# A change to a kernel

A Trainium2 kernel in Tile for eight cores. Each change is traced through the code before it is run; then its result is given, and at the end why.

## The inputs

From the reference program:

~~~python
kernel_name = 'mk_conv_preact_d2_conv_nchw192_b24503'
~~~

The reference program's inputs, by name, type and shape, before any split over the cores:

~~~text
x: bfloat16 [8, 192, 64, 64]
L0_conv_w1: bfloat16 [24, 192]
L0_conv_b1: bfloat16 [24]
L0_conv_a1: bfloat16 [1]
L0_conv_w2: bfloat16 [24, 192]
L0_conv_b2: bfloat16 [24]
L0_conv_a2: bfloat16 [1]
L0_conv_wa: bfloat16 [192, 192]
L0_conv_ba: bfloat16 [192]
L0_conv_aa: bfloat16 [1]
L1_conv_m0: bfloat16 [192, 3, 1]
L1_conv_m1: bfloat16 [192, 3, 3]
L1_conv_m2: bfloat16 [192, 3, 3]
L1_conv_m3: bfloat16 [192, 1, 3]
L1_conv_b0: bfloat16 [192, 3, 1]
L1_conv_b1: bfloat16 [192, 3, 1]
L1_conv_b2: bfloat16 [192, 3, 1]
L1_conv_b3: bfloat16 [192, 1, 1]
L1_conv_f0: bfloat16 [192, 3, 1]
L1_conv_f1: bfloat16 [192, 3, 1]
L1_conv_f2: bfloat16 [192, 3, 1]
~~~

## The kernel

This version passes the check below. Parts that the changes do not touch are left out, as marked.

~~~python
from contextlib import ExitStack
import ml_dtypes
import numpy as np
import concourse.bass as bass
from concourse import mybir
BF = mybir.dt.bfloat16
F = mybir.dt.float32
I32 = mybir.dt.int32
AF = mybir.ActivationFunctionType
ALU = mybir.AluOpType
AX = mybir.AxisListType
ENG = mybir.EngineType
NSET = 9
UNITS = [(0, k) for k in range(8)] + [(4 + i, 0) for i in range(4)] + [(t, k) for t in range(1, 4) for k in range(8)] + [(8, 7)]
NU = len(UNITS)
PACK = [(u // 3, u % 3) for u in range(30)] + [(10 + u // 2, u % 2) for u in range(7)]
NPACK = 14
NDR = 7
GSC = 1.0 / (6.0 * 4096)
GN1 = (3072.0, 2560.0)
SAFE = 3600.0
def input_shard_spec():
    return {"x": (("core_a", "core_b", "hbm"), None, None, None)}
def _chan(t, r):
    c = r % 42
    if t < 4:
        return 42 * t + c
    if t < 8:
        return 168 + 6 * (t - 4) + c % 6
    return 168 + c if c < 24 else None
SEL = []
for _t in range(NSET):
    for _h in range(2):
        if any(_chan(_t, r) is not None and _chan(_t, r) // 96 == _h for r in range(42)):
            SEL.append((_t, _h))
def _consts():
    p96 = np.arange(96)
    g96 = (p96[:, None] // 6 == p96[None, :] // 6).astype(np.float32) / (6.0 * 4096)
    r = np.arange(126)
    mask = (r[:, None] % 42 == np.arange(42)[None, :]).astype(np.float32)
# ... lines 41 to 60 left out
def kernel(tc, ins, outs):
    nc = tc.nc
    out = outs[0]
    v, s, g, te, sy = nc.vector, nc.scalar, nc.gpsimd, nc.tensor, nc.sync
# ... lines 65 to 71 left out
    with ExitStack() as top:
        cp = top.enter_context(tc.sbuf_pool(name="const", bufs=1))
        dp = top.enter_context(tc.tile_pool(name="dram", bufs=1, space=bass.MemoryType.DRAM))
        C = cp.tile([128, big.shape[1]], F, name="C")
        SL = cp.tile([96, len(SEL), 126], BF, name="SL")
        m3 = cp.tile([96, 2, 2, 3], BF, name="m3")
        mr = cp.tile([96, 2, 2], F, name="mr")
        wz = cp.tile([128, 512], BF, name="wz")
        v.memset(wz[:], 0.0)
        IB = cp.tile([128, 132], BF, name="IB")
        identb, selb = IB[:, 0:128], IB[:, 128:132]
        XR = cp.tile([126, 4, 4096], BF, name="XR")
        XS = cp.tile([126, 5, 512], BF, name="XS")
        x2pack = cp.tile([126, NPACK, 512], BF, name="x2pack")
        RW = cp.tile([126, NSET, 16], F, name="RW")
        WX = cp.tile([128, 2, NSET, 126], BF, name="WX")
        W1 = cp.tile([126, NSET, 126], BF, name="W1")
        W2 = cp.tile([128, NSET, 126], BF, name="W2")
        W3 = cp.tile([128, 2, NSET, 210], BF, name="W3")
        st2 = cp.tile([96, 2, 7, 6], F, name="st2")
        sa2 = cp.tile([96, 2, 2, 2], F, name="sa2")
        wk = top.enter_context(tc.sbuf_pool(name="l1w", bufs=2))
        xhs = [cp.tile([128, 512], BF, name=f"xh{i}") for i in range(3)]
        u1s = [cp.tile([128, 2, 512], BF, name=f"u1{i}") for i in range(4)]
        mv2 = cp.tile([96, 2, 2], F, name="mv2")
        me2 = cp.tile([96, 2, 2], F, name="me2")
        gm2 = cp.tile([126, NSET, 2], F, name="gm2")
        va2 = cp.tile([126, NSET], F, name="va2")
        rs2 = cp.tile([126, NSET], F, name="rs2")
        nm2 = cp.tile([126, NSET], F, name="nm2")
        sz = cp.tile([126, NSET], F, name="sz")
        bz = cp.tile([126, 2, NSET], F, name="bz")
        s.preload_act_table_set("natural_log_exp_and_others")
        x2d = dp.tile([192, 4096], BF, name="x2d")
        mhalf = cp.tile([128, NSET], F, name="mhalf")
# ... lines 107 to 111 left out
        with ExitStack() as att:
            ap = att.enter_context(tc.sbuf_pool(name="att", bufs=1))
            X = ap.tile([97, 2, 4096], BF, name="X")
            Q = ap.tile([128, 4096], BF, name="Q")
            K = ap.tile([128, 1024], BF, name="K")
            V = ap.tile([128, 32, 193], BF, name="V")
            def warm(dst, n):
                for _ in range(n):
                    te.matmul(dst, wz[:, 0 : dst.shape[0]], wz[:], start=True, stop=True)
            xh = x.rearrange("(h p) n -> p h n", p=96)
            w1n = ap.tile([64, 192], BF, name="w1n")
            wan = ap.tile([96, 2, 192], BF, name="wan")
            al = ap.tile([128, 3], BF, name="al")
            W = ap.tile([97, 2, 256], BF, name="W")
# ... lines 126 to 140 left out
            for i, nm in enumerate(("a1", "a2", "aa")):
                g.dma_start(out=al[:, i : i + 1], in_=ins["L0_conv_" + nm][:].unsqueeze(0).to_broadcast([128, 1]))
            R = ap.tile([96, 2, 43], BF, name="R")
            st1 = ap.tile([96, 2, 6, 6], F, name="st1")
            mv1 = ap.tile([96, 2, 2], F, name="mv1")
            sa1 = ap.tile([96, 3, 2], F, name="sa1")
            alf = ap.tile([128, 3], F, name="alf")
            var1 = ap.tile([96, 2], F, name="var1")
            rs1 = ap.tile([96, 2], F, name="rs1")
            nmp = ap.tile([96, 2, 2, 97], BF, name="nmp")
            nm1 = ap.tile([96, 2], F, name="nm1")
            g.memset(nmp[:], 0.0)
            sp = ap.tile([96, 2, 24], F, name="sp")
            e1 = ap.tile([96, 2, 24], F, name="e1")
            tf = ap.tile([96, 2, 9], F, name="tf")
            bb = ap.tile([96, 2, 10], F, name="bb")
            Yq = ap.tile([128, 1024], BF, name="Yq")
            Yr = ap.tile([128, 1024], BF, name="Yr")
            flag = ap.tile([1, 1], I32, name="flag")
            g.memset(V[:, :, 192:193], 1.0)
            sp_ = att.enter_context(tc.psum_pool(name="sps", bufs=3))
            mb = att.enter_context(tc.sbuf_pool(name="mb", bufs=2))
            with ExitStack() as pro:
                pp = pro.enter_context(tc.psum_pool(name="pro", bufs=1))
                pw = pro.enter_context(tc.sbuf_pool(name="prow", bufs=1))
                rl = pro.enter_context(tc.sbuf_pool(name="rl", bufs=1))
                jk = pw.tile([96, 1024], BF, name="jk")
                Y32 = pw.tile([128, 1024], F, name="Y32")
                SQ = pw.tile([128, 2, 1024], BF, name="SQ")
                ks = pw.tile([128, 2], F, name="ks")
                km = pw.tile([128, 1], F, name="km")
                nmx = pw.tile([128, 2], F, name="nmx")
                mx2 = pw.tile([1, 2], F, name="mx2")
                pro.enter_context(tc.manual_schedule(engines={ENG.PE, ENG.Activation, ENG.DVE, ENG.Pool}))
                scr = pp.tile([128, 512], F, name="scr", tag="scr")
                for t_ in xhs:
                    v.memset(t_[96:128], 1.0)
                warm(scr[:], 24)
                for i, (h, a, b) in enumerate(((0, 1024, 2048), (1, 1024, 2048), (1, 3584, 4096))):
                    s.activation(jk[:, 0 : b - a], X[0:96, h, a:b], AF.Identity, accum_out=sa1[:, i, 0:1])
# ... lines 181 to 191 left out
                for h in range(2):
                    pt = sp_.tile([96, 256], BF, name="pt", tag="S")
# ... lines 194 to 198 left out
                gs = pp.tile([96, 2, 2], F, name="gs", tag="small")
# ... lines 200 to 212 left out
                v.tensor_tensor(out=nmp[:, :, 1, 96], in0=nm1[:], in1=nmp[:, :, 0, 96], op=ALU.subtract)
                v.tensor_scalar(out=W[0:96, 0, :], in0=pts[0][:], scalar1=rs1[:, 0:1], scalar2=None, op0=ALU.mult)
                s.activation(W[0:96, 1, :], pts[1][:], AF.Identity, scale=rs1[:, 1:2])
                def qkmm(ps, c, h, b):
                    for a in range(4):
                        o0 = 1024 * a + 512 * b
                        te.matmul(ps[32 * a : 32 * a + 32, :], W[:, h, c : c + 32], X[:, h, o0 : o0 + 512], start=h == 0, stop=h == 1, skip_group_check=True)
                def qkstt(r, ps, d, dst, **kw):
                    v.scalar_tensor_tensor(out=dst, in0=r, scalar=alf[:, d : d + 1], in1=ps, op0=ALU.mult, op1=ALU.add, **kw)
                def vmm(i, pool, tag):
                    pv = pool.tile([128, 2, 512], F, name="pv", tag=tag)
                    for b in range(4):
                        m = 8 * b + i
                        dst = pv[:, b // 2, 192 * (b % 2) : 192 * (b % 2) + 192]
                        for h in range(2):
                            te.matmul(dst, X[:, h, 128 * m : 128 * m + 128], W[:, h, 64:256], start=(h == 0 and b % 2 == 0), stop=h == 1, skip_group_check=True)
                    return pv
                def vout(i, pv, pool):
                    src = pv[:, :, 0:384]
                    r = pool.tile([128, 768], F, name="rv", tag="rv")
                    rv = r[:].rearrange("p (a c) -> p a c", a=2)
                    s.activation(rv, src, AF.Relu, scale=-1.0)
                    v.scalar_tensor_tensor(
                        out=V[:, 4 * i : 4 * i + 4, 0:192].rearrange("p (a b) c -> p a b c", a=2),
                        in0=rv.rearrange("p a (b c) -> p a b c", b=2), scalar=alf[:, 2:3],
                        in1=src.rearrange("p a (b c) -> p a b c", b=2), op0=ALU.mult, op1=ALU.add,
                    )
                US = {}
                def vst(i, pv):
                    src = pv[:, :, 0:384]
                    US[i] = [mb.tile([128, 768], F, name="us", tag=f"us{n}", bufs=3) for n in range(2)]
                    s.activation(US[i][0][:].rearrange("p (a c) -> p a c", a=2), src, AF.Relu, scale=-1.0)
                    s.copy(out=US[i][1][:].rearrange("p (a c) -> p a c", a=2), in_=src)
                def vfin(i):
                    r, u = US[i]
                    v.scalar_tensor_tensor(
                        out=V[:, 4 * i : 4 * i + 4, 0:192], in0=r[:].rearrange("p (a c) -> p a c", a=4), scalar=alf[:, 2:3],
                        in1=u[:].rearrange("p (a c) -> p a c", a=4), op0=ALU.mult, op1=ALU.add,
                    )
                kp = [sp_.tile([128, 512], F, name="kp", tag="S") for _ in range(2)]
                qp = sp_.tile([128, 2, 512], F, name="qp", tag="S")
                kr = [rl.tile([128, 512], F, name="kr", tag=f"kr{b}") for b in range(2)]
                qr = rl.tile([128, 2, 512], F, name="qr", tag="qr")
                pbv = pp.tile([97, 256], F, name="pbv", tag="small")
# ... lines 257 to 266 left out
                pk = pp.tile([128, 1], F, name="pk", tag="small")
# ... lines 268 to 291 left out
                pn = pp.tile([128, 2, 8, 4], F, name="pn", tag="small")
# ... lines 293 to 298 left out
                pf = pp.tile([1, 2, 128], F, name="pf", tag="small")
# ... lines 300 to 314 left out
            with tc.If(unsafe > 0):
                with ExitStack() as sl:
                    lp = sl.enter_context(tc.sbuf_pool(name="slow", bufs=1))
                    lq = sl.enter_context(tc.psum_pool(name="slowp", bufs=1))
                    Km = lp.tile([128, 4, 1024], BF, name="Km")
                    mcol = lp.tile([128, 1], F, name="mcol")
                    hb = lp.tile([128, 2], BF, name="hb")
                    Z = lp.tile([128, 128], BF, name="Z")
                    m8 = lp.tile([128, 8], F, name="m8")
                    for a in range(4):
                        v.tensor_scalar(out=Km[:, a, :], in0=K[:], scalar1=C[:, 394 + a : 395 + a], scalar2=None, op0=ALU.mult)
                    v.memset(Z[:], 0.0)
                    zr = Z[:].rearrange("p (a b) -> p a b", a=4)
                    with tc.For_i(0, 32) as i:
                        cols = bass.ds(i * 128, 128)
                        for j in range(8):
                            ps = lq.tile([128, 512], F, name="ps", tag=f"ps{j % 2}")
                            te.matmul(ps[:], Q[:, cols], Km[:, j // 2, 512 * (j % 2) : 512 * (j % 2) + 512], start=True, stop=True)
                            v.tensor_reduce(out=m8[:, j : j + 1], in_=ps[:], axis=AX.X, op=ALU.max)
                        v.tensor_reduce(out=mcol[:], in_=m8[:], axis=AX.X, op=ALU.max, negate=True)
                        v.tensor_copy(out=hb[:, 0:1], in_=mcol[:])
                        v.tensor_tensor(out=hb[:, 1:2], in0=mcol[:], in1=hb[:, 0:1], op=ALU.subtract)
                        v.tensor_copy(out=zr[:, :, 24:26], in_=hb[:].unsqueeze(1).to_broadcast([128, 4, 2]))
                        pt = lq.tile([128, 128], F, name="pt", tag="ps0")
                        te.matmul(pt[:], Z[:], identb[:], start=True, stop=True)
                        v.tensor_tensor(out=Q[:, cols], in0=pt[:], in1=Q[:, cols], op=ALU.add)
            with ExitStack() as loop:
                accp = loop.enter_context(tc.psum_pool(name="accp", bufs=1))
                pbuf = loop.enter_context(tc.sbuf_pool(name="pbuf", bufs=6))
                nbatch = 64
                Pt = {}
                acc = {}
                ON = {}
                def qk(b):
                    nb = b // 8
                    St = [sp_.tile([128, 2, 512], F, name="S", tag="S") for _ in range(2)]
                    for i in range(4):
                        te.matmul(
                            St[i // 2][:, i % 2, :],
                            K[32 * i : 32 * i + 32, 128 * (b % 8) : 128 * (b % 8) + 128],
                            Q[32 * i : 32 * i + 32, 512 * nb : 512 * nb + 512],
                            start=True, stop=True,
                        )
                    for i in range(2):
                        P = pbuf.tile([128, 2, 512], BF, name="P", tag="P")
                        s.activation(P[:], St[i][:], AF.Exp)
                        Pt[b, i] = P
                def newacc(nb):
                    acc[nb] = [accp.tile([128, 512], F, name=f"acc{i}", tag=f"acc{i}") for i in range(2)]
                    ON[nb] = mb.tile([128, 4, 192], BF, name="on")
                def pvm(b):
                    nb, m0 = b // 8, (b % 8) * 4
                    if m0 == 0 and nb > 0:
                        newacc(nb)
                    for pr in range(2):
                        for i in range(4):
                            m = m0 + i
                            for n in range(2):
                                te.matmul(
                                    acc[nb][pr][:, 193 * n : 193 * n + 193],
                                    Pt[b, i // 2][:, i % 2, 256 * pr + 128 * n : 256 * pr + 128 * n + 128],
                                    V[:, m, :],
                                    start=(m == 0 and n == 0), stop=m == 31, skip_group_check=True,
                                )
                        if b % 8 == 7:
                            rec = mb.tile([128, 2], F, name="rec", tag=f"rec{pr}")
                            a2 = acc[nb][pr][:, 0:386].rearrange("p (a b) -> p a b", a=2)
                            v.reciprocal(out=rec[:], in_=a2[:, :, 192])
                            v.tensor_tensor(
                                out=ON[nb][:, 2 * pr : 2 * pr + 2, :], in0=a2[:, :, 0:192],
                                in1=rec[:].unsqueeze(2).to_broadcast([128, 2, 192]), op=ALU.mult,
                            )
                def tr(nb, prs=(0, 1)):
                    T = sp_.tile([128, 2, 512], F, name="T", tag="S")
                    n0, n1 = 2 * prs[0], 2 * prs[-1] + 2
                    for n in range(n0, n1):
                        for h in range(2):
                            te.matmul(T[0:96, h, 128 * n : 128 * n + 128], ON[nb][:, n, 96 * h : 96 * h + 96], identb[:], start=n == n0, stop=n == n1 - 1, skip_group_check=True)
                    c0, c1 = 128 * n0, 128 * n1
                    sls = [X[0:96, h, 512 * nb + c0 : 512 * nb + c1] for h in range(2)]
                    if nb < 7:
                        for h in range(2):
                            v.tensor_tensor(out=sls[h], in0=T[0:96, h, c0:c1], in1=sls[h], op=ALU.add)
                        for h in range(2):
                            v.bn_stats(out=st2[:, h, nb, :], in_=sls[h])
                        return
                    return T, sls
                def res7(T, sls, pr, h):
                    c0 = 256 * pr
                    v.scalar_tensor_tensor(out=sls[h], in0=T[0:96, h, c0 : c0 + 256], scalar=1.0, in1=sls[h], op0=ALU.mult, op1=ALU.add, accum_out=sa2[:, h, pr, 0:1])
                    jk2 = mb.tile([96, 256], BF, name="jk2")
                    s.activation(jk2[:], sls[h], AF.Square, accum_out=sa2[:, h, pr, 1:2])
                def spread(nb):
                    cols = slice(512 * nb, 512 * nb + 512)
                    sy.dma_start(out=x2d[:, cols].rearrange("(h p) n -> p h n", p=96), in_=X[0:96, :, cols])
                    for j in range(3):
                        sy.dma_start(out=XR[42 * j : 42 * j + 42, :, cols], in_=x2d[0:168, cols].rearrange("(t p) n -> p t n", p=42))
                        if nb < 7:
                            r0 = 42 * j + 6 * nb
                            sy.dma_start(out=XS[r0 : r0 + 6, 0:4, :], in_=x2d[168:192, cols].rearrange("(t p) n -> p t n", p=6))
                        else:
                            sy.dma_start(out=XS[42 * j : 42 * j + 24, 4, :], in_=x2d[168:192, cols])
                TB = ap.tile([96, 2, 3, 16], F, name="TB")
                BT = ap.tile([96, 2, 10], F, name="BT")
                BH = ap.tile([96, 2, 20], BF, name="BH")
                tab = dp.tile([192, 3, 16], F, name="tab")
                btab = dp.tile([20, 192], BF, name="btab")
                def pload():
                    col = 0
                    with nc.allow_non_contiguous_dma(reason="small parameter rows"):
                        for nm, wd in (("m0", 3), ("m1", 9), ("m2", 9), ("m3", 3), ("f0", 3), ("f1", 3), ("f2", 3), ("b0", 3), ("b1", 3), ("b2", 3), ("b3", 1)):
                            sy.dma_start(out=R[:, :, col : col + wd], in_=ins["L1_conv_" + nm].rearrange("(h p) a b -> p h (a b)", p=96))
                            col += wd
                    sy.dma_start(out=SL[:].rearrange("p a b -> p (a b)"), in_=sdram[:, :])
                def trans():
                    v.scalar_tensor_tensor(out=e1[:], in0=R[:, :, 0:24], scalar=-1.0, in1=R[:, :, 0:24], op0=ALU.mult, op1=ALU.min)
                    v.tensor_scalar(out=tf[:], in0=R[:, :, 24:33], scalar1=40.0, scalar2=-40.0, op0=ALU.min, op1=ALU.max)
                    s.activation(e1[:], e1[:], AF.Exp)
                    s.activation(tf[:], tf[:], AF.Exp, scale=2.0)
                    s.activation(e1[:], e1[:], AF.Ln, bias=1.0)
                def params():
# ... lines 436 to 440 left out
                    tmp = ap.tile([96, 2, 3, 3], F, name="tmp")
                    r3 = ap.tile([96, 2, 3], F, name="r3")
                    r1 = ap.tile([96, 2, 1], F, name="r1")
                    s0 = sp[:, :, 0:3]
                    b0, b1, b2, b3 = bb[:, :, 0:3], bb[:, :, 3:6], bb[:, :, 6:9], bb[:, :, 9:10]
                    def tt(o_, a, b, op):
                        v.tensor_tensor(out=o_, in0=a, in1=b, op=op)
# ... lines 448 to 489 left out
                def biases():
                    T = sp_.tile([20, 2, 1024], BF, name="TB2", tag="S")
                    for h in range(2):
                        te.transpose(T[:, h, 0:96], BH[:, h, :], identb[:96, :96])
                    bs = ap.tile([20, 2, 96], BF, name="bs")
# ... lines 495 to 512 left out
                def weights():
                    mk = mask42.unsqueeze(1).to_broadcast([126, NSET, 42])
                    col = lambda c: RW[:, :, c : c + 1].to_broadcast([126, NSET, 42])
                    for i in range(3):
                        c0 = 42 * i
                        for sd in range(2):
                            g.tensor_tensor(out=WX[0:126, sd, :, c0 : c0 + 42], in0=mk, in1=col(i), op=ALU.mult)
                        g.tensor_tensor(out=W1[:, :, c0 : c0 + 42], in0=mk, in1=col(3 + i), op=ALU.mult)
                        g.tensor_tensor(out=W2[0:126, :, c0 : c0 + 42], in0=mk, in1=col(6 + i), op=ALU.mult)
                    for i in range(2):
                        g.tensor_tensor(out=W3[0:126, i, :, 84:126], in0=mk, in1=col(9 + i), op=ALU.mult)
                def gn2(a, b):
                    v.tensor_tensor(out=va2[:, a:b], in0=gm2[:, a:b, 0], in1=gm2[:, a:b, 0], op=ALU.mult)
                    v.tensor_tensor(out=va2[:, a:b], in0=gm2[:, a:b, 1], in1=va2[:, a:b], op=ALU.subtract)
                    v.tensor_scalar(out=va2[:, a:b], in0=va2[:, a:b], scalar1=0.0, scalar2=1e-5, op0=ALU.max, op1=ALU.add)
                    g.tensor_tensor(out=rs2[:, a:b], in0=va2[:, a:b], in1=mhalf[:126, a:b], op=ALU.pow)
                def gn2b(a, b):
                    v.scalar_tensor_tensor(out=nm2[:, a:b], in0=gm2[:, a:b, 0], scalar=-1.0, in1=rs2[:, a:b], op0=ALU.mult, op1=ALU.mult)
                    v.tensor_tensor(out=sz[:, a:b], in0=RW[:, a:b, 11], in1=rs2[:, a:b], op=ALU.mult)
                    if b == a + 1:
                        v.scalar_tensor_tensor(out=bz[:, :, a], in0=RW[:, a, 11:12].to_broadcast([126, 2]), scalar=nm2[:, a:b], in1=RW[:, a, 12:14], op0=ALU.mult, op1=ALU.add)
                        return
                    for i in range(2):
                        v.tensor_tensor(out=bz[:, i, a:b], in0=RW[:, a:b, 11], in1=nm2[:, a:b], op=ALU.mult)
                    for i in range(2):
                        v.tensor_tensor(out=bz[:, i, a:b], in0=bz[:, i, a:b], in1=RW[:, a:b, 12 + i], op=ALU.add)
                with tc.manual_schedule(engines={ENG.PE, ENG.Activation, ENG.DVE, ENG.Pool}):
                    LAG = 1
                    newacc(0)
                    for b in range(nbatch + LAG):
                        if b < nbatch:
                            qk(b)
                        else:
                            s.preload_act_table_set("sigmoid_and_others")
                        if b == 0:
                            warm(acc[0][0][:], 8)
                            vout(2, pvs[2], mb)
                            vfin(1)
                        if b == 3:
                            pload()
                        if b >= LAG:
                            d = b - LAG
                            pvm(d)
                            if d >= 8 and d % 8 == 1:
                                tr(d // 8 - 1)
                                spread(d // 8 - 1)
                            if d == 58:
# ... lines 560 to 563 left out
                                v.tensor_tensor(out=me2[:, :, 1], in0=me2[:, :, 1], in1=mv2[:, :, 1], op=ALU.add)
                                v.tensor_scalar(out=me2[:], in0=me2[:], scalar1=3584.0, scalar2=None, op0=ALU.mult)
                        if 1 <= b < 6:
                            vout(b + 2, vmm(b + 2, sp_, "S"), mb)
                        if b == 0:
                            v.tensor_copy(out=Yr[:], in_=Yq[:])
# ... lines 570 to 578 left out
                        if b == 20:
                            weights()
                    Ts = [tr(7, (pr,)) for pr in range(2)]
                    gs2 = sp_.tile([126, 2, 512], F, name="gs2", tag="S")
                    te.matmul(gs2[:, 0, 0:2], C[:96, 398:524], me2[:, 0, :], start=True, stop=False)
                    for pr in range(2):
                        res7(*Ts[pr], pr, 0)
                        te.matmul(gs2[:, 0, 0:2], C[:96, 398:524], sa2[:, 0, pr, :], start=False, stop=pr == 1)
                    v.tensor_copy(out=gm2[:, 0, :], in_=gs2[:, 0, 0:2])
                    gn2(0, 1)
                    for pr in range(2):
                        res7(*Ts[pr], pr, 1)
                    gn2b(0, 1)
                    spread(7)
        with ExitStack() as l1:
            wf = l1.enter_context(tc.sbuf_pool(name="l1f", bufs=2))
            p1 = l1.enter_context(tc.psum_pool(name="p1", bufs=2))
            p2 = l1.enter_context(tc.psum_pool(name="p2", bufs=1))
            p3 = l1.enter_context(tc.psum_pool(name="p3", bufs=1))
            def gn2split():
                for pr in range(2):
                    v.tensor_tensor(out=me2[:], in0=me2[:], in1=sa2[:, :, pr, :], op=ALU.add)
                v.tensor_copy(out=m3[:, :, :, 0], in_=me2[:])
                v.tensor_tensor(out=mr[:], in0=me2[:], in1=m3[:, :, :, 0], op=ALU.subtract)
                v.tensor_copy(out=m3[:, :, :, 1], in_=mr[:])
                v.tensor_tensor(out=m3[:, :, :, 2], in0=mr[:], in1=m3[:, :, :, 1], op=ALU.subtract)
            def gn2mm():
                gs2 = p3.tile([126, NSET, 6], F, name="gs2", tag="P3")
                for n, (t, h) in enumerate(SEL):
                    if t > 0:
                        same = [i for i, (t_, _) in enumerate(SEL) if t_ == t]
                        te.matmul(gs2[:, t, :], SL[:, n, :], m3[:, h].rearrange("p a b -> p (a b)"), start=n == same[0], stop=n == same[-1], skip_group_check=True)
                v.tensor_reduce(out=gm2[:, 1:NSET, :], in_=gs2[:, 1:NSET, :].rearrange("p t (a b) -> p t a b", a=2), axis=AX.X, op=ALU.add)
                v.tensor_scalar(out=gm2[:, 1:NSET, :], in0=gm2[:, 1:NSET, :], scalar1=GSC, scalar2=None, op0=ALU.mult)
            for u, (t, k) in enumerate(UNITS):
# ... lines 614 to 623 left out
            recv = [
                dp.tile([8, 126, 512], BF, name=f"recv{p}") if p < NDR else wf.tile([126, 8, 512], BF, name=f"recv{p}", bufs=1)
# ... lines 626 to 629 left out
            def f0(u):
                t, k = UNITS[u]
                xs = XR[:, t, 512 * k : 512 * k + 512] if t < 4 else XS[:, t - 4, :]
                if u > 0:
                    z = wk.tile([126, 2, 512], F, name="z", tag="z")
                    for i in range(2):
                        e = v if u <= 1 and i == 1 else g
                        e.tensor_scalar(out=z[:, i, :], in0=xs, scalar1=sz[:, t : t + 1], scalar2=bz[:, i, t : t + 1], op0=ALU.mult, op1=ALU.add)
                    ZZ[u] = z
                e = g if u >= NU - 2 else v
                e.tensor_scalar(out=xhs[u % 3][0:126, :], in0=xs, scalar1=rs2[:, t : t + 1], scalar2=nm2[:, t : t + 1], op0=ALU.mult, op1=ALU.add)
            def f1(u):
                t = UNITS[u][0]
                T0[u] = wk.tile([126, 2, 512], BF, name="T0", tag="T0")
                if u == 0:
                    for i in range(2):
                        s.activation(T0[u][:, i, :], XR[:, 0, 0:512], AF.Tanh, scale=sz[:, 0:1], bias=bz[:, i, 0:1])
                else:
                    s.activation(T0[u][:], ZZ[u][:], AF.Tanh)
                P1[u] = p1.tile([126, 2, 512], F, name="P1", tag="P1")
                for i in range(2):
                    te.matmul(P1[u][:, i, :], WX[:, i, t, :], xhs[u % 3][:], start=True, stop=False)
                for i in range(2):
                    te.matmul(P1[u][:, i, :], W1[:, t, :], T0[u][:, i, :], start=False, stop=True)
            def f2a(u):
                t = UNITS[u][0]
                T1[u] = wk.tile([126, 2, 512], BF, name="T1", tag="T1")
                s.activation(T1[u][:], P1[u][:], AF.Tanh, bias=RW[:, t, 14:15])
            def f2b(u):
                t = UNITS[u][0]
                v.scalar_tensor_tensor(out=u1s[u % 4][0:126], in0=T1[u][:], scalar=RW[:, t, 15:16], in1=P1[u][:], op0=ALU.mult, op1=ALU.add)
                P2[u] = p2.tile([126, 2, 512], F, name="P2", tag="P2")
                if u <= 1:
                    warm(P2[u][:, 0, :], 4 - 2 * u)
                for i in range(2):
                    te.matmul(P2[u][:, i, :], W2[:, t, :], u1s[u % 4][:, i, :], start=True, stop=True)
            def f3a(u):
                T2[u] = wk.tile([126, 2, 512], BF, name="T2", tag="T2")
                s.activation(T2[u][:], P2[u][:], AF.Tanh)
            def f3u(u):
                t = UNITS[u][0]
                p, a = PACK[u]
                if a == 0:
                    pool, tag = (p1, "P1") if p >= NPACK - 2 else (p3, "P3")
                    P3[p] = pool.tile([126, 2, 512], F, name="P3", tag=tag)
                c0 = 84 - 42 * a
                for i in range(2):
                    te.matmul(P3[p][:, i, :], W3[:, 0, t, c0 : c0 + 126], u1s[u % 4][:, i, :], start=a == 0, stop=False, skip_group_check=True)
            def f3b(u):
                t = UNITS[u][0]
                p, a = PACK[u]
                f3u(u)
                last = bool(packed(u))
                c0 = 84 - 42 * a
                for i in range(2):
                    te.matmul(P3[p][:, i, :], W3[0:126, 1, t, c0 : c0 + 126], T2[u][:, i, :], start=False, stop=last, skip_group_check=True)
            def packed(u):
                return [PACK[u][0]] if 0 <= u < NU and (u == NU - 1 or PACK[u + 1][0] != PACK[u][0]) else []
            def rows(p):
                return 126 if p < 10 else 24 if p == NPACK - 1 else 84
            def f4a(p):
                f4l(p)
                f4m(p)
            def f4l(p):
                n = rows(p)
                lo = wf.tile([126, 512], F, name="lo", tag="lo")
                if p >= NPACK - 3:
                    s.copy(out=lo[:n], in_=P3[p][:n, 0, :])
                else:
                    v.tensor_copy(out=lo[:n], in_=P3[p][:n, 0, :])
                FF[p] = lo
            def f4m(p):
                n, ps, lo = rows(p), P3[p], FF[p]
                su = wf.tile([126, 2, 512], F, name="su", tag="su")
                v.scalar_tensor_tensor(out=su[:n, 0, :], in0=ps[:n, 1, :], scalar=-1.0, in1=lo[:n], op0=ALU.mult, op1=ALU.min)
                v.scalar_tensor_tensor(out=su[:n, 1, :], in0=lo[:n], scalar=-1.0, in1=ps[:n, 1, :], op0=ALU.mult, op1=ALU.min)
                FF[p] = su
            def f4s(p):
                n = rows(p)
                sg = wf.tile([126, 2, 512], F, name="sg", tag="sg")
                d = wf.tile([126, 512], F, name="d", tag="d")
                s.activation(sg[:n], FF[p][:n], AF.Sigmoid)
                FF[p] = sg, d
                if p < NPACK - 3:
                    f4d(p)
            def f4d(p):
                n = rows(p)
                sg, d = FF[p]
                e = v if p >= NPACK - 3 else g
                e.tensor_tensor(out=d[:n], in0=sg[:n, 1, :], in1=sg[:n, 0, :], op=ALU.subtract)
                FF[p] = d
            def f4abs(p):
                s.activation(FF[p][: rows(p)], FF[p][: rows(p)], AF.Abs)
            def f4b(p):
                n = rows(p)
                d = FF[p]
                if p < NPACK - 3:
                    v.scalar_tensor_tensor(out=d[:n], in0=d[:n], scalar=-1.0, in1=d[:n], op0=ALU.mult, op1=ALU.max)
                o = wf.tile([126, 512], BF, name="o", tag="o")
                v.scalar_tensor_tensor(out=o[:n], in0=d[:n], scalar=1e-6, in1=x2pack[:n, p, :], op0=ALU.max, op1=ALU.add)
                if p < NDR:
                    full = recv[p][:, 0:n, :]
                    rv = full.rearrange("r p f -> p r f")
                    inc = cc.remote_dma_broadcast_einops(full, o[:n], remote_sem=cc.sems[p], repeat="R p f -> S R p f")
                else:
                    full = recv[p][0:n]
                    rv = full
                    inc = cc.remote_dma_broadcast_einops(full, o[:n], remote_sem=cc.sems[p], repeat="R p f -> S p R f")
                cc.wait_inc(cc.sems[p], inc, acquire=[full])
                for u in range(NU):
                    if PACK[u][0] != p:
                        continue
                    a = PACK[u][1]
                    t, k = UNITS[u]
                    r0 = 42 * a
                    if t < 4:
                        sy.dma_start(out=outc[42 * t : 42 * t + 42, :, 512 * k : 512 * k + 512], in_=rv[r0 : r0 + 42, :])
                    elif t < 8:
                        c0 = 168 + 6 * (t - 4)
                        for kk in range(7):
                            sy.dma_start(out=outc[c0 : c0 + 6, :, 512 * kk : 512 * kk + 512], in_=rv[r0 + 6 * kk : r0 + 6 * kk + 6, :])
                    else:
                        sy.dma_start(out=outc[168:192, :, 3584:4096], in_=rv[r0 : r0 + 24, :])
            with tc.manual_schedule(engines={ENG.PE, ENG.Activation, ENG.DVE}):
                scr = p3.tile([128, 2, 512], F, name="scr", tag="P3")
                warm(scr[:, 0, :], 9)
                f0(0)
                f0(1)
                f1(0)
# ... lines 759 to 761 left out
                gn2mm()
                f2a(0)
                f2b(0)
                for i in range(1, NU):
                    if i + 1 < NU:
                        f1(i + 1)
                    for p in packed(i - 4):
                        f4s(p)
                    if i >= 2:
                        f3a(i - 2)
                    f2a(i)
                    if i == 1:
                        gn2(1, NSET)
                    else:
                        f2b(i - 1)
                    if i >= NU - 2:
                        for p in packed(i - 6 if i == NU - 2 else i - 5):
                            f4b(p)
                    for p in packed(i - 3):
                        if i < NU - 1:
                            f4a(p)
                    if i == 2:
                        gn2b(1, NSET)
                    if i >= 2:
                        f3b(i - 2)
                    if i + 2 < NU:
                        f0(i + 2)
                    if i < NU - 3:
                        for p in packed(i - 5):
                            f4b(p)
                pa, pb, pc = range(NPACK - 3, NPACK)
                f3a(NU - 2)
                f4l(pa)
                f2b(NU - 1)
                f4m(pa)
                f3a(NU - 1)
                f3b(NU - 2)
                f4s(pa)
                f4l(pb)
                f3b(NU - 1)
                f4d(pa)
                f4m(pb)
                f4l(pc)
                f4abs(pa)
                f4s(pb)
                f4b(pa)
                f4m(pc)
                f4d(pb)
                f4s(pc)
                f4abs(pb)
                f4b(pb)
                f4d(pc)
                f4abs(pc)
                f4b(pc)
~~~

## The check

Each version is built for the chip and then run in the instruction-level simulator with its race detector on. The run must end, and the outputs must be finite and agree with the reference within bounds. A version can fail by a data race, a semaphore race, a deadlock, NaN or inf, wrong values, a read of memory that it has not written, or a refusal by the build. The simulator fills memory that was never written with NaN and refuses most reads of bytes that still belong to an earlier tile. Tile gives a tile its slot at its first write; tiles of one tag take their slots in the order in which the code first writes them, while other ready work may be reordered; a deadlock over slots is found when the kernel is built.

## Change 1, to the kernel above

~~~diff
--- before.py
+++ after.py
@@ -13,8 +13,8 @@
 NSET = 9
 UNITS = [(0, k) for k in range(8)] + [(4 + i, 0) for i in range(4)] + [(t, k) for t in range(1, 4) for k in range(8)] + [(8, 7)]
 NU = len(UNITS)
-PACK = [(u // 3, u % 3) for u in range(30)] + [(10 + u // 2, u % 2) for u in range(7)]
-NPACK = 14
+PACK = [(u // 3, u % 3) for u in range(33)] + [(11 + u // 2, u % 2) for u in range(4)]
+NPACK = 13
 NDR = 7
 GSC = 1.0 / (6.0 * 4096)
 GN1 = (3072.0, 2560.0)
@@ -157,6 +157,7 @@
             Yq = ap.tile([128, 1024], BF, name="Yq")
             Yr = ap.tile([128, 1024], BF, name="Yr")
             flag = ap.tile([1, 1], I32, name="flag")
+            fl2 = ap.tile([1, 1], F, name="fl2")
             g.memset(V[:, :, 192:193], 1.0)
             sp_ = att.enter_context(tc.psum_pool(name="sps", bufs=3))
             mb = att.enter_context(tc.sbuf_pool(name="mb", bufs=2))
@@ -232,6 +233,10 @@
                     r = pool.tile([128, 768], F, name="rv", tag="rv")
                     rv = r[:].rearrange("p (a c) -> p a c", a=2)
                     s.activation(rv, src, AF.Relu, scale=-1.0)
+                    vstt(i, pv, r)
+                def vstt(i, pv, r):
+                    src = pv[:, :, 0:384]
+                    rv = r[:].rearrange("p (a c) -> p a c", a=2)
                     v.scalar_tensor_tensor(
                         out=V[:, 4 * i : 4 * i + 4, 0:192].rearrange("p (a b) c -> p a b c", a=2),
                         in0=rv.rearrange("p a (b c) -> p a b c", b=2), scalar=alf[:, 2:3],
@@ -343,11 +348,13 @@
                 pbuf = loop.enter_context(tc.sbuf_pool(name="pbuf", bufs=6))
                 nbatch = 64
                 Pt = {}
+                SS = {}
                 acc = {}
                 ON = {}
                 def qk(b):
                     nb = b // 8
                     St = [sp_.tile([128, 2, 512], F, name="S", tag="S") for _ in range(2)]
+                    SS[0] = St[0]
                     for i in range(4):
                         te.matmul(
                             St[i // 2][:, i % 2, :],
@@ -357,25 +364,38 @@
                         )
                     for i in range(2):
                         P = pbuf.tile([128, 2, 512], BF, name="P", tag="P")
-                        s.activation(P[:], St[i][:], AF.Exp)
+                        if b == 0:
+                            for c in range(2):
+                                s.activation(P[:, c, :], St[i][:, c, :], AF.Exp)
+                        else:
+                            s.activation(P[:], St[i][:], AF.Exp)
                         Pt[b, i] = P
                 def newacc(nb):
                     acc[nb] = [accp.tile([128, 512], F, name=f"acc{i}", tag=f"acc{i}") for i in range(2)]
                     ON[nb] = mb.tile([128, 4, 192], BF, name="on")
+                def pvt(b, pr, i):
+                    m = (b % 8) * 4 + i
+                    for n in range(2):
+                        te.matmul(
+                            acc[b // 8][pr][:, 193 * n : 193 * n + 193],
+                            Pt[b, i // 2][:, i % 2, 256 * pr + 128 * n : 256 * pr + 128 * n + 128],
+                            V[:, m, :],
+                            start=(m == 0 and n == 0), stop=m == 31, skip_group_check=True,
+                        )
                 def pvm(b):
-                    nb, m0 = b // 8, (b % 8) * 4
-                    if m0 == 0 and nb > 0:
+                    nb = b // 8
+                    if b % 8 == 0 and nb > 0:
                         newacc(nb)
+                    if b == 0:
+                        for i in range(4):
+                            for pr in range(2):
+                                pvt(b, pr, i)
+                            if i == 2:
+                                qk(1)
+                        return
                     for pr in range(2):
                         for i in range(4):
-                            m = m0 + i
-                            for n in range(2):
-                                te.matmul(
-                                    acc[nb][pr][:, 193 * n : 193 * n + 193],
-                                    Pt[b, i // 2][:, i % 2, 256 * pr + 128 * n : 256 * pr + 128 * n + 128],
-                                    V[:, m, :],
-                                    start=(m == 0 and n == 0), stop=m == 31, skip_group_check=True,
-                                )
+                            pvt(b, pr, i)
                         if b % 8 == 7:
                             rec = mb.tile([128, 2], F, name="rec", tag=f"rec{pr}")
                             a2 = acc[nb][pr][:, 0:386].rearrange("p (a b) -> p a b", a=2)
@@ -529,9 +549,6 @@
                 def gn2b(a, b):
                     v.scalar_tensor_tensor(out=nm2[:, a:b], in0=gm2[:, a:b, 0], scalar=-1.0, in1=rs2[:, a:b], op0=ALU.mult, op1=ALU.mult)
                     v.tensor_tensor(out=sz[:, a:b], in0=RW[:, a:b, 11], in1=rs2[:, a:b], op=ALU.mult)
-                    if b == a + 1:
-                        v.scalar_tensor_tensor(out=bz[:, :, a], in0=RW[:, a, 11:12].to_broadcast([126, 2]), scalar=nm2[:, a:b], in1=RW[:, a, 12:14], op0=ALU.mult, op1=ALU.add)
-                        return
                     for i in range(2):
                         v.tensor_tensor(out=bz[:, i, a:b], in0=RW[:, a:b, 11], in1=nm2[:, a:b], op=ALU.mult)
                     for i in range(2):
@@ -540,13 +557,18 @@
                     LAG = 1
                     newacc(0)
                     for b in range(nbatch + LAG):
-                        if b < nbatch:
+                        if b == 1:
+                            pass
+                        elif b < nbatch:
                             qk(b)
                         else:
                             s.preload_act_table_set("sigmoid_and_others")
                         if b == 0:
-                            warm(acc[0][0][:], 8)
-                            vout(2, pvs[2], mb)
+                            warm(acc[0][0][:], 4)
+                            v.tensor_copy(out=fl2[:], in_=SS[0][0:1, 0, 0:1])
+                            r2 = mb.tile([128, 768], F, name="rv", tag="rv")
+                            v.tensor_scalar(out=r2[:].rearrange("p (a c) -> p a c", a=2), in0=pvs[2][:, :, 0:384], scalar1=-1.0, scalar2=0.0, op0=ALU.mult, op1=ALU.max)
+                            vstt(2, pvs[2], r2)
                             vfin(1)
                         if b == 3:
                             pload()
@@ -581,14 +603,21 @@
                     Ts = [tr(7, (pr,)) for pr in range(2)]
                     gs2 = sp_.tile([126, 2, 512], F, name="gs2", tag="S")
                     te.matmul(gs2[:, 0, 0:2], C[:96, 398:524], me2[:, 0, :], start=True, stop=False)
+                    warm(acc[7][0][:], 3)
                     for pr in range(2):
                         res7(*Ts[pr], pr, 0)
                         te.matmul(gs2[:, 0, 0:2], C[:96, 398:524], sa2[:, 0, pr, :], start=False, stop=pr == 1)
-                    v.tensor_copy(out=gm2[:, 0, :], in_=gs2[:, 0, 0:2])
-                    gn2(0, 1)
+                    warm(acc[7][0][:], 9)
+                    v.tensor_scalar(out=nm2[:, 0:1], in0=gs2[:, 0, 0:1], scalar1=-1.0, scalar2=None, op0=ALU.mult)
+                    v.tensor_tensor(out=va2[:, 0:1], in0=nm2[:, 0:1], in1=nm2[:, 0:1], op=ALU.mult)
+                    v.tensor_scalar(out=va2[:, 0:1], in0=gs2[:, 0, 1:2], scalar1=va2[:, 0:1], scalar2=0.0, op0=ALU.subtract, op1=ALU.max)
+                    g.tensor_scalar(out=rs2[:, 0:1], in0=va2[:, 0:1], scalar1=1e-5, scalar2=-0.5, op0=ALU.add, op1=ALU.pow)
+                    v.tensor_tensor(out=gm2[:, 0, 0:1], in0=nm2[:, 0:1], in1=RW[:, 0, 11:12], op=ALU.mult)
                     for pr in range(2):
                         res7(*Ts[pr], pr, 1)
-                    gn2b(0, 1)
+                    v.scalar_tensor_tensor(out=bz[:, :, 0], in0=rs2[:, 0:1].to_broadcast([126, 2]), scalar=gm2[:, 0, 0:1], in1=RW[:, 0, 12:14], op0=ALU.mult, op1=ALU.add)
+                    v.tensor_tensor(out=sz[:, 0:1], in0=RW[:, 0, 11:12], in1=rs2[:, 0:1], op=ALU.mult)
+                    v.tensor_tensor(out=nm2[:, 0:1], in0=nm2[:, 0:1], in1=rs2[:, 0:1], op=ALU.mult)
                     spread(7)
         with ExitStack() as l1:
             wf = l1.enter_context(tc.sbuf_pool(name="l1f", bufs=2))
@@ -670,7 +699,7 @@
                 t = UNITS[u][0]
                 p, a = PACK[u]
                 if a == 0:
-                    pool, tag = (p1, "P1") if p >= NPACK - 2 else (p3, "P3")
+                    pool, tag = (p1, "P1") if p == NPACK - 1 else (p3, "P3")
                     P3[p] = pool.tile([126, 2, 512], F, name="P3", tag=tag)
                 c0 = 84 - 42 * a
                 for i in range(2):
@@ -686,14 +715,14 @@
             def packed(u):
                 return [PACK[u][0]] if 0 <= u < NU and (u == NU - 1 or PACK[u + 1][0] != PACK[u][0]) else []
             def rows(p):
-                return 126 if p < 10 else 24 if p == NPACK - 1 else 84
+                return 126 if p < 11 else 66 if p == NPACK - 1 else 84
             def f4a(p):
                 f4l(p)
                 f4m(p)
             def f4l(p):
                 n = rows(p)
                 lo = wf.tile([126, 512], F, name="lo", tag="lo")
-                if p >= NPACK - 3:
+                if p == NPACK - 2:
                     s.copy(out=lo[:n], in_=P3[p][:n, 0, :])
                 else:
                     v.tensor_copy(out=lo[:n], in_=P3[p][:n, 0, :])
@@ -710,12 +739,12 @@
                 d = wf.tile([126, 512], F, name="d", tag="d")
                 s.activation(sg[:n], FF[p][:n], AF.Sigmoid)
                 FF[p] = sg, d
-                if p < NPACK - 3:
+                if p < NPACK - 2:
                     f4d(p)
             def f4d(p):
                 n = rows(p)
                 sg, d = FF[p]
-                e = v if p >= NPACK - 3 else g
+                e = v if p == NPACK - 1 else g
                 e.tensor_tensor(out=d[:n], in0=sg[:n, 1, :], in1=sg[:n, 0, :], op=ALU.subtract)
                 FF[p] = d
             def f4abs(p):
@@ -723,7 +752,7 @@
             def f4b(p):
                 n = rows(p)
                 d = FF[p]
-                if p < NPACK - 3:
+                if p < NPACK - 2:
                     v.scalar_tensor_tensor(out=d[:n], in0=d[:n], scalar=-1.0, in1=d[:n], op0=ALU.mult, op1=ALU.max)
                 o = wf.tile([126, 512], BF, name="o", tag="o")
                 v.scalar_tensor_tensor(out=o[:n], in0=d[:n], scalar=1e-6, in1=x2pack[:n, p, :], op0=ALU.max, op1=ALU.add)
@@ -751,8 +780,6 @@
                     else:
                         sy.dma_start(out=outc[168:192, :, 3584:4096], in_=rv[r0 : r0 + 24, :])
             with tc.manual_schedule(engines={ENG.PE, ENG.Activation, ENG.DVE}):
-                scr = p3.tile([128, 2, 512], F, name="scr", tag="P3")
-                warm(scr[:, 0, :], 9)
                 f0(0)
                 f0(1)
                 f1(0)
@@ -762,11 +789,13 @@
                 gn2mm()
                 f2a(0)
                 f2b(0)
+                pa, pb, pc = range(NPACK - 3, NPACK)
                 for i in range(1, NU):
                     if i + 1 < NU:
                         f1(i + 1)
-                    for p in packed(i - 4):
-                        f4s(p)
+                    if i < NU - 2:
+                        for p in packed(i - 4):
+                            f4s(p)
                     if i >= 2:
                         f3a(i - 2)
                     f2a(i)
@@ -774,11 +803,10 @@
                         gn2(1, NSET)
                     else:
                         f2b(i - 1)
-                    if i >= NU - 2:
-                        for p in packed(i - 6 if i == NU - 2 else i - 5):
-                            f4b(p)
-                    for p in packed(i - 3):
-                        if i < NU - 1:
+                    if i == NU - 1:
+                        f4b(pa)
+                    if i < NU - 3:
+                        for p in packed(i - 3):
                             f4a(p)
                     if i == 2:
                         gn2b(1, NSET)
@@ -786,29 +814,25 @@
                         f3b(i - 2)
                     if i + 2 < NU:
                         f0(i + 2)
-                    if i < NU - 3:
+                    if i < NU - 2:
                         for p in packed(i - 5):
                             f4b(p)
-                pa, pb, pc = range(NPACK - 3, NPACK)
+                    if i == NU - 3:
+                        f4a(pa)
+                    if i == NU - 2:
+                        f4s(pa)
+                f4l(pb)
                 f3a(NU - 2)
-                f4l(pa)
                 f2b(NU - 1)
-                f4m(pa)
+                f4m(pb)
                 f3a(NU - 1)
                 f3b(NU - 2)
-                f4s(pa)
-                f4l(pb)
+                f4s(pb)
                 f3b(NU - 1)
-                f4d(pa)
-                f4m(pb)
-                f4l(pc)
-                f4abs(pa)
-                f4s(pb)
-                f4b(pa)
-                f4m(pc)
                 f4d(pb)
+                f4a(pc)
+                f4abs(pb)
                 f4s(pc)
-                f4abs(pb)
                 f4b(pb)
                 f4d(pc)
                 f4abs(pc)
~~~

### Trace

1. Hunks in order.
- PACK/NPACK: 13 packs, triples for u<33, then pairs; touches x2pack, recv, `cc.sems`, P3.
- `fl2`: a new [1,1] fp32 tile in `ap`.
- `vout` split into ACT Relu plus `vstt`.
- `SS`, and exp of batch 0 in halves of P.
- `pvt` factored out; batch 0 has its order changed, with `qk(1)` inside `pvm(0)`.
- `gn2b` loses its one-column branch.
- b==1 skips `qk`; b==0 does 4 warm matmuls, the `fl2` copy, a DVE relu into `r2` (tag rv), `vstt`.
- Tail: warms into `acc[7][0]`; set-0 statistics rewritten over nm2, va2, rs2, gm2, bz, sz.
- P3 pool choice, `rows`, `f4l`, `f4s`, `f4d`, `f4b` thresholds.
- `scr` of tag P3 and 9 warms removed.
- Layer-1 loop and its epilogue reordered.

2. Pack numbers. UNITS has 8+4+24+1 = 37 entries. The first list is u=0..32, p=0..10, a=0..2. The second is four entries: u=33,34 give p=11 with a=0,1; u=35,36 give p=12 with a=0,1. The total is 33+4 = 37. `rows`: p<11 gives 126; p=11 gives 84; p=12 holds unit 35 (t=3, 42 rows) and unit 36 (t=8, 24 rows), so 42+24 = 66, matching `66 if p == NPACK - 1`.

3. Output of p=12. `f4b` for u=36 has r0=42 and stores `rv[r0 : r0 + 24, :]`, rows 42 to 65, inside `recv[12][0:66]`. W3 columns for a=1 start at 42 and run to 168, below 210; its block at 84:126 lands on output rows 42 to 83. P3[12] rows 0 to 125 are all written by the a=0 matmul with start. The x2pack fill (lines 614 to 623) and the cc setup (626 to 629) are left out; whether they handle t=8 at a=1 cannot be read. x2pack shrinks by 1024 bytes per partition, and one recv tile of 8 KiB goes, so space only falls apart from `fl2`.

4. `fl2`. `v.tensor_copy(out=fl2[:], in_=SS[0][0:1, 0, 0:1])` is called at b=0 after `qk(0)`, which set SS[0] to St[0] and wrote bank 0 with its i=0 matmul. It is a DVE read of one PSUM element, which is legal. Nothing reads fl2. Could the read collide with ACT's exp of the same bank? The Trainium skill's PSUM page says two engines on one bank and quadrant collide even read against read; Tile orders same-bank pairs of engines within a tensor, which closes it.

5. DVE relu. `tensor_scalar(... scalar1=-1.0, scalar2=0.0, op0=mult, op1=max)` gives max(-x,0), the same as Relu with scale -1. Input is [128,2,384] in PSUM and output 768 fp32 in `r2`. `vstt` then takes r2 from SBUF and pvs[2] from PSUM, one PSUM tensor input. `vstt` is defined in the same scope before any call runs. V group 2 gets the same values.

6. Batch 0 and `qk(1)`. At b=1 the loop passes, then `pvm(0)` runs i=0,1,2 for both pr, then `qk(1)`, then i=3. Does `Pt[1, i]` exist before `pvm(1)`? That runs at b=2, after. Is `qk(1)` run twice or never? The b==1 arm skips it, `if i == 2` fires once. Later batches take the old path: d=7 still meets `b % 8 == 7` and newacc(1) comes at d=8.

7. Accumulation order in batch 0. For each pr the first matmul is m=0, n=0 with start, which clears that bank; n=1 finds clear bits and overwrites; m=1..3 add. acc0 and acc1 are separate banks, and qk(1) writes S banks, so no start clears a partial sum. The 4 warms on acc[0][0] precede its start and are wiped.

8. Slots of tag S (3). `qk(0)` holds two and pvs[2], as its use shows, presumably one. `qk(1)` needs two: it waits for the release of two among pvs[2] (the DVE `vstt`), St[0] (exp halves and fl2) and St[1] (its exp halves). These DVE and ACT instructions stand earlier and do not depend on PE work after qk(1). `vmm(3)` then waits for the third of them. Could PE block in qk(1) before feeding pvt i=3? Nothing among those waits needs pvt i=3. No cycle. The allocation of pvs is in left-out lines.

9. P tiles. With b==0 the two exps write `P[:, c, :]` for c=0,1, all of P. pvt i reads `Pt[0, i//2][:, i % 2]`, the half already written in ACT order with a semaphore from Tile. This is clean.

10. Set-0 statistics. Old: nm2 = -mean·rs2, bz = w·nm2 + bias, sz = w·rs2. New: nm2 = -mean; va2 = mean²; then `(gs2[...,1] subtract va2) max 0`; Pool adds 1e-5 and raises to -0.5; gm2[:,0,0] = -mean·w; bz = rs2·gm2 + RW[12:14]; sz = w·rs2; nm2 = nm2·rs2. Algebra agrees. The Pool instruction reads va2 in SBUF only. Its neighbour before it used pow on Pool as a tensor op; here pow has an immediate. The Trainium skill does not say anything against it.

11. Does a later reader need gm2[:,0,1] or the old nm2? `gn2(1, NSET)` and `gn2b(1, NSET)` start at column 1; f0 and f1 of t=0 read rs2, nm2, sz, bz column 0, all written before. nm2 is overwritten in place after its last use as -mean (gm2 product). The removed `gn2b` branch had only the (0,1) caller among printed lines.

12. Warms in the tail. `warm(acc[7][0][:], 3)` and 9 more write a bank whose last readers are the reciprocal and multiply of pr=0; Tile waits for them. gs2 is in its own S slot, so the open group keeps its bits. Two Ts plus gs2 fill the 3 slots as before. No later tile is read from acc.

13. Layer-1 loop, early and middle. Removing `scr` leaves gn2mm's gs2 as the first P3 tile; P3[0] follows when its reduce is done. For p=8 (last u=26): f3b(26) at i=28, f4a at 29, f4s at 30, f4b at 31. For p=9 (last 29): f4a at 32, f4s at 33, f4b at 34, allowed by `i < NU - 2` (35).

14. Tail, pa=10 (last 32): f3b(32) at i=34, then `f4a(pa)` at the end of i=34; `f4s(pa)` at 35, and `p < NPACK - 2` includes its f4d on Pool; `f4b(pa)` at 36 with the DVE abs form. The guards at 35 and 36 stop packed(32) from repeating f4a or f4s. Each runs once and FF goes su, (sg,d), d.

15. Tail, pb=11. P3[11] is first written by f3b(33) at i=35 in p3, after f4a(10) read P3[10]. f4a(10) needs only f3b(32), earlier on PE. f3b(34) closes the group at i=36 (`packed(34)`). Then f4l on ACT, f4m, f4s (no f4d inside), f4d on Pool, f4abs, f4b without the DVE abs. Complete.

16. Tail, pc=12. P3[12] takes a P1 slot at f3b(35), after f1(36). P1[35] sits in the other slot; its last reader is f2b(35) at i=36, earlier on DVE. f4a(pc) follows f3b(36); f4s, f4d on DVE, f4abs, f4b follow. P2 has one buffer: f2b(36) writes it after f3a(35), which stands before. ACT's `f4l(pb)` before f3a(35) waits on f3b(34), whose T2[34] came from f3a(34) at i=36. No cycle appears.

17. wf tags with bufs 2: d[12] waits for f4b(10), d[11] for f4b(9); sg[12] for f4d(10) on Pool; o[12] for the send of o[10]. All are issued earlier, so they resolve.

18. Forecast. No fault follows from the printed lines. The riskiest new access is the 66-row pack with unit 36 at a=1, closed for the printed part by `rv[r0 : r0 + 24, :]` against 42+24 rows; next is qk(1) inside pvm(0), closed by DVE and ACT work that precedes it. What remains open lies in the unseen fill of x2pack, the broadcast helper, and the pow immediate on Pool. A pass is forecast.

Verdict before the run: it passes the check (chance of passing: 83 in 100).

### Result

The version was refused by the build.

~~~text
AssertionError: tensor_scalar on nc.gpsimd: op0=add and op1=pow must each be one of bypass, add, subtract, mult, max, min, is_equal, is_gt, is_ge, is_le, is_lt, the Pool engine's TENSOR_SCALAR op set (neuron-cc: NCC_IXCG966 "Instruction engine check failed (Pool)"; a bit-vector op pair is a Vector-engine-only form there, NCC_IBIR766). not_equal and the bit-vector ops run on nc.vector.tensor_scalar; divide, pow, mod and abs_max on neither engine's tensor_scalar
~~~

## Trying a fix

The message names a `tensor_scalar` on `nc.gpsimd` with op0=add and op1=pow, and says that pow is in neither engine's `tensor_scalar` set. The printed line is the change's `g.tensor_scalar(out=rs2[:, 0:1], ... scalar1=1e-5, scalar2=-0.5, op0=ALU.add, op1=ALU.pow)`. The replaced `gn2(0, 1)` added 1e-5 on `v` and raised to the power with `g.tensor_tensor` against `mhalf`, a form that the build accepted. A repair must supply (va2 + 1e-5) to the power -0.5 without a scalar pow. Moving the line to `v` would not do, since pow is refused there too. So the add becomes a DVE instruction and pow stays on Pool as a tensor operation; `mhalf` likely holds -0.5, as `gn2` relies on. The other printed pow, in `gn2`, already has that form, and the printed Pool `tensor_scalar` in `f0` uses mult and add.

~~~diff
--- before.py
+++ after.py
@@ -612,5 +612,6 @@
                     v.tensor_tensor(out=va2[:, 0:1], in0=nm2[:, 0:1], in1=nm2[:, 0:1], op=ALU.mult)
                     v.tensor_scalar(out=va2[:, 0:1], in0=gs2[:, 0, 1:2], scalar1=va2[:, 0:1], scalar2=0.0, op0=ALU.subtract, op1=ALU.max)
-                    g.tensor_scalar(out=rs2[:, 0:1], in0=va2[:, 0:1], scalar1=1e-5, scalar2=-0.5, op0=ALU.add, op1=ALU.pow)
+                    v.tensor_scalar(out=va2[:, 0:1], in0=va2[:, 0:1], scalar1=1e-5, scalar2=None, op0=ALU.add)
+                    g.tensor_tensor(out=rs2[:, 0:1], in0=va2[:, 0:1], in1=mhalf[:126, 0:1], op=ALU.pow)
                     v.tensor_tensor(out=gm2[:, 0, 0:1], in0=nm2[:, 0:1], in1=RW[:, 0, 11:12], op=ALU.mult)
                     for pr in range(2):
~~~

Both new lines use forms that the kernel already builds with, and the arithmetic of set 0 is unchanged: variance clamped at 0, then 1e-5 added, then the inverse root. No tile or slot is added, and Tile orders the DVE add before the Pool read. The build stopped early, so a second fault may be hidden in `qk(1)` inside `pvm(0)`, the reordered tail, or the unseen fill for 13 packs. Their printed order holds, so a pass is likely. Chance of passing: 86 in 100.

The patched version passed the check.

The pass confirms that moving 1e-5 to a Vector `tensor_scalar` and the power to a Pool `tensor_tensor` cures the fault. The build no longer stops, and no second fault showed in the simulator; the patched version was not run on a chip. It gives up the fused add and power, at the price of one more Vector instruction. That `mhalf` holds -0.5 was a guess at left-out lines. No other printed place needs mending.

## Why change 1 failed

The rule that decides the case comes from the build's message: on Pool, both operations of a `tensor_scalar` have to be in a fixed set, which differs from what a `tensor_tensor` there may use. The message adds that pow is refused in a Vector `tensor_scalar` too. Before the change these values went through `gn2(0, 1)`, whose Pool instruction took its exponent from a tile and whose add ran on Vector. The refusal comes while the kernel is built, before any simulation.

On a chip. The build refuses this version, so no program exists and nothing reaches a chip.

The trace in hindsight. Step 10 went wrong. It saw the exact change, "Its neighbour before it used pow on Pool as a tensor op; here pow has an immediate", and closed it on the ground that nothing spoke against it. The absence of a rule is not a rule: legality of pow in `tensor_tensor` was carried over to `tensor_scalar` unchecked.

The printed code gave a hint. `gn2` adds 1e-5 in a Vector `tensor_scalar` and then takes the exponent from a whole tile, `mhalf`, although an immediate would have been shorter. That points to the scalar form being unavailable, though it does not prove it.

Step 18 named the pow immediate as an open remainder, after the 66-row pack and `qk(1)`, and still forecast a pass. Step 10's algebra holds, and the patched version keeps it; the fault lay in the instruction's form.

To carry over. When a change moves an ALU operation to another instruction form or another engine, check it against the set allowed for that instruction on that engine; pow is accepted here in a Pool `tensor_tensor` and refused in a `tensor_scalar` on Pool and on Vector.
